# A change to a kernel

A Trainium2 kernel in raw Bass. Each change is traced through the code before it is run; then its result is given, and at the end why.

## The inputs

From the reference program:

~~~python
kernel_name = 'mk_sandwich_d1_jaxref_r8_4d51bd'
~~~

The reference program's inputs, by name, type and shape:

~~~text
L0_attn_x: float32 [4, 512, 128]
L0_attn_Wq: float32 [128, 128]
L0_attn_Wk: float32 [128, 128]
L0_attn_Wv: float32 [128, 128]
L0_attn_Wo: float32 [128, 128]
L0_ffn_w_ln1: float32 [128]
L0_ffn_Wq: float32 [128, 1024]
L0_ffn_Wkva: float32 [128, 48]
L0_ffn_Wkvb: float32 [16, 512]
L0_ffn_Wo: float32 [1024, 128]
L0_ffn_w_ln2: float32 [128]
L0_ffn_Wgate: float32 [128, 8]
L0_ffn_expert_bias: float32 [8]
L0_ffn_Wg: float32 [8, 128, 64]
L0_ffn_Wu: float32 [8, 128, 64]
L0_ffn_Wd: float32 [8, 64, 128]
L0_ffn_sWg: float32 [1, 128, 64]
L0_ffn_sWu: float32 [1, 128, 64]
L0_ffn_sWd: float32 [1, 64, 128]
~~~

## The kernel

This version passes the check below. Parts that the changes do not touch are left out, as marked.

~~~python
from contextlib import ExitStack
import concourse.bass as bass
from concourse import mybir
F32 = mybir.dt.float32
F32R = mybir.dt.float32r
BF16 = mybir.dt.bfloat16
ALU = mybir.AluOpType
ACT = mybir.ActivationFunctionType
AX = mybir.AxisListType
P = 128
B, T, C = 4, 512, 128
NT = T // P
H = 16
G, HG = 4, 4
D1 = C // H
NOPE, ROPE, LAT = 32, 32, 16
D2 = NOPE + ROPE
DK2 = LAT + ROPE
# ... lines 19 to 24 stand in the diff
UNITS = 10
# ... lines 26 to 30 left out
def first_group(layer, b):
# ... lines 32 to 41 stand in the diff
                 ("combT", 0), ("pairB", 0), ("pairA", 1), ("pairB", 1), ("pairA", 2), ("pairB", 2), ("pairA", 3),
# ... lines 43 to 61 stand in the diff
                ((8, 2), "ropeB", 3), ((8, 3), "load2", 0), ((9, 0), "load2", 1), ((9, 1), "load2", 2),
                ((9, 2), "load2", 3))
# ... lines 64 to 76 stand in the diff
                ((17, 3), "ropeA", 3), ((18, 0), "ropeB", 3), ((21, 0), "load2", 0), ((22, 0), "load2", 1),
                ((23, 0), "load2", 2), ((24, 0), "load2", 3))
    plan += row(0, ((20, 0), "experts_in", 0))
    plan += row(0, ((18, 1), "o2T", 0), ((18, 2), "o2y", 0), ((18, 3), "rms2", 0), ((20, 1), "x3T", 0), ((20, 2), "logit", 0),
# ... lines 81 to 87 stand in the diff
                ((24, 2), "ropeA", 3), ((24, 3), "ropeB", 3), ((25, 0), "load2", 0), ((26, 0), "load2", 1),
# ... lines 89 to 92 left out
    return sorted(plan, key=lambda e: (e[0], e[1]))
# ... lines 94 to 101 stand in the diff
BANK0, NORM0, JOB0, TILE0, TURN_OF = {}, {}, {}, {}, []
_n = [0, 0, 0, 0]
for _, _, _stage, _b, _part in BESIDE:
    BANK0[_stage, _b, _part], NORM0[_stage, _b], JOB0[_stage, _b, _part], TILE0[_stage, _b] = _n
# ... lines 106 to 109 left out
for _, _, _stage, _b, _part in BESIDE:
# ... lines 111 to 113 left out
for _, _, _stage, _b, _ in BESIDE:
# ... lines 115 to 117 left out
def block_program(nc, x, wqkv, wo1, wkva, wq_nope, wq_rope, wkvb, wo2, ln1w, ln2w, wgate, gbias, wgu, wgu_s, wd,
                  wd_s, ident, masks, rope1, ropek, ropeq, rank, expert_rows, out):
    with ExitStack() as ctx:
        def sb(name, shape, dt=F32):
            return ctx.enter_context(nc.sbuf_tensor(name, shape, dt))
        def sem(name):
            return ctx.enter_context(nc.semaphore(name))
        wqkv_sb = sb("wqkv_sb", [P, 5, C])
# ... lines 126 to 134 left out
        ident_sb = sb("ident_sb", [P, P])
        identb = sb("identb", [P, P], BF16)
        maskb = sb("maskb", [P, 2, P], BF16)
        rope1_sb = sb("rope1_sb", [P, 2, T])
        ropek_sb = sb("ropek_sb", [P, 2, T])
        ropeq_sb = sb("ropeq_sb", [P, 2, T])
        rank_sb = sb("rank_sb", [P, NT, E])
        erow = sb("erow", [P, 4, P], F32R)
        half = sb("half", [P, NT])
# ... lines 144 to 154 stand in the diff
        vc = sb("vc", [P, NT, C])
        QS1 = sb("QS1", [P, H, T], BF16)
        KS1 = sb("KS1", [P, H, T], BF16)
        V1 = sb("V1", [P, NT, H, 32])
        QC = sb("QC", [P, 2, 2, T], F32R)
        QS2 = sb("QS2", [P, H, T], F32R)
        K1 = sb("K1", [P, 2, T], F32R)
        K2 = sb("K2", [P, 2, T], F32R)
        V2 = sb("V2", [P, 2, NT, 32])
# ... lines 164 to 174 left out
        mx = sb("mx", [P, NT])
        CT = sb("CT", [P, T], F32R)[:]
# ... lines 177 to 180 left out
        masks_sb = pc_flat[:, 0:2 * P].rearrange("p (a b) -> p a b", a=2)
# ... lines 182 to 185 left out
        HH = q_flat[:, 0:5 * T].rearrange("p (n t) -> p n t", t=T)
# ... lines 187 to 189 left out
        y_c = k_flat[:, 0:T].rearrange("p (t c) -> p t c", t=NT)
# ... lines 191 to 196 left out
        lg, probs, eq, key, s1, s2, comb = (gates[:, k] for k in range(7))
        room1 = sb("room1", [P, 4 * T])
        qp = room1[:, 0:3 * T // 2].bitcast(BF16).rearrange("p (a t) -> p a t", a=3)
        kp = room1[:, 3 * T // 2:3 * T].bitcast(BF16).rearrange("p (a t) -> p a t", a=3)
        xT1 = room1[:, 3 * T:4 * T]
        ON2 = room1[:, 0:2 * T].rearrange("p (t c) -> p t c", t=NT)
        hres = [sb("hres0", [P, NT, C])[:], room1[:, 3 * T:4 * T].rearrange("p (t c) -> p t c", t=NT),
                room1[:, 2 * T:3 * T].rearrange("p (t c) -> p t c", t=NT),
                k_flat[:, T:2 * T].rearrange("p (t c) -> p t c", t=NT)]
        scr_q = nc.dram_tensor("scr_q", [B, 3, P, T], BF16, kind="Internal")
        scr_k = nc.dram_tensor("scr_k", [B, 5, P, T], BF16, kind="Internal")
# ... lines 208 to 217 stand in the diff
        st_ready, exp_done = sem("st_ready"), sem("exp_done")
# ... lines 219 to 226 stand in the diff
        high1, middle1, rest1, low1 = sem("high1"), sem("middle1"), sem("rest1"), sem("low1")
        stored1 = sem("stored1")
        stack1_in = [sem(f"stack1_in{g}") for g in range(G)]
        vc_ready, v1_ready, v2_ready = sem("vc_ready"), sem("v1_ready"), sem("v2_ready")
        k_high, k_low = sem("k_high"), sem("k_low")
        ont_ready, y_ready = sem("ont_ready"), sem("y_ready")
        q_high, q_low = sem("q_high"), sem("q_low")
        q_stored = [sem("q_stored0"), sem("q_stored1")]
        stack2_in = [sem(f"stack2_in{g}") for g in range(G)]
        gate_in, gate_exp, comb_ready, ct_high, ct_low = (sem("gate_in"), sem("gate_exp"), sem("comb_ready"),
# ... lines 237 to 249 stand in the diff
                    if n >= -2:
# ... lines 251 to 255 left out
        @block.sync
        def _(sp):
            x_seq = x.rearrange("(b n p) c -> b p n c", b=B, p=P)
            out_seq = out.rearrange("(b n p) c -> b p n c", b=B, p=P)
# ... lines 260 to 265 stand in the diff
                g = m % G
                sp.wait_ge(m_copied, m + 1)
# ... lines 268 to 270 left out
                else:
                    sp.dma_start(QS2[MROW:MROW + 2, HG * g:HG * g + HG, :].bitcast(F32),
                                 MP[0:2 * HG, m % 2, :]).then_inc(m_stacked[g], 16)
            def ln1(b, _):
                if b == 0:
# ... lines 276 to 289 stand in the diff
                for a in range(3):
                    sp.dma_start(QS1[24 * a:24 * a + 24, heads, :],
                                 scr_q[b].rearrange("a (d h) t -> (a d) h t", h=H)[:, heads, :]).then_inc(stack1_in[g], 16)
# ... lines 293 to 296 left out
                def _(b, part):
                    c = QTILE[stage, b, part]
                    sp.wait_ge(q_low, c + 1)
                    tile = part if stage == "qabs" else 2 + part
                    sp.dma_start(scr_2[b, tile].rearrange("a p t -> p a t"), QC[:, c % 2, :, :].bitcast(F32))\
                      .then_inc(q_stored[c % 2], 16)
                return _
            def load2(b, g):
                tiles = [QTILE["qabs", b, 0], QTILE["qabs", b, 1], QTILE["ropeB", b, g]]
# ... lines 306 to 312 stand in the diff
                for a in range(2):
# ... lines 314 to 323 left out
            def fin(b, _):
                sp.wait_ge(out_ready, b + 1)
                sp.dma_start(out_seq[b], xs[b][:]).then_inc(out_sent, 16)
# ... lines 327 to 330 left out
        def _(pe):
# ... lines 332 to 392 left out
                mm.then_inc(o_turned, 1)
# ... lines 394 to 399 stand in the diff
                        pe.wait_ge(stack2_in[m % G], 96 * (SEQ[m] + 1))
# ... lines 401 to 414 left out
            def turnmax(n, _):
# ... lines 416 to 424 left out
                mm.then_inc(bank_full, 1)
# ... lines 426 to 431 stand in the diff
                        mm = pe.transpose(dst[:, P * t:P * t + P], xn[:, t, :], ident_sb[:])
                    mm.then_inc(bank_full, 1)
                return _
# ... lines 435 to 440 stand in the diff
            def k1(b, _):
# ... lines 442 to 470 left out
                def _(b, part):
                    pe.wait_ge(ont_ready, ready(b))
                    dst = bank(BANK0[stage, b, 0])
                    for t in range(NT):
                        for a, w in enumerate(weights):
                            mm = pe.matmul(dst[:, P * t:P * t + P], ONT[:, a, P * t:P * t + P], w, start=(a == 0),
                                           stop=(a == len(weights) - 1))
                    mm.then_inc(bank_full, 1)
# ... lines 479 to 526 left out
            def y3(b, _):
                pe.wait_ge(h_ready, 5 * (b + 1))
                dst = bank(BANK0["y3", b, 0])
                for t in range(NT):
                    pe.matmul(dst[:, P * t:P * t + P], HH[0:I, 4, P * t:P * t + P], wds_sb, start=True, stop=False)
                    for k in range(4):
# ... lines 533 to 540 stand in the diff
                qabs=qabs, ropeA=ropeA, o2T=o2T,
# ... lines 542 to 544 left out
        def _(act):
            def main(n, hh):
                if 0 <= n < NG:
                    h = HG * (n % G) + hh
                    u = n * UNITS + 5 * (hh // 2) + 2 * (hh % 2)
                    scale = (D1 if LAYER[n] == 1 else D2) ** -0.5
# ... lines 551 to 557 stand in the diff
                           .then_inc(exp_done, 1)
# ... lines 559 to 567 left out
            def full(u):
                act.wait_ge(bank_full, u + 1)
                return ps[:, SIDE + u % 2, :]
# ... lines 571 to 580 left out
                act.sem_inc(bank_read[BANK0["turnmax", m, 0] % 2], 1)
            def take(stage, dst, ready, scale=1.0):
                def _(b, part):
                    src = full(BANK0[stage, b, part])
                    act.activation(dst, src, ACT.Copy, scale=scale).then_inc(ready, 1)
                    act.wait_ge(ready, b + 1)
                    act.sem_inc(bank_read[BANK0[stage, b, part] % 2], 1)
                return _
            def parts1(b, _):
                for k, (stage, parts) in enumerate((("q1", qp), ("k1", kp))):
# ... lines 591 to 598 stand in the diff
                    act.activation(parts[:, 1, :], terms[:, j % 2, 0, :], ACT.Copy).then_inc(middle1, 1)
# ... lines 600 to 605 left out
                act.sem_inc(bank_read[BANK0["v1", b, 0] % 2], 1)
            def turned(stage):
                def _(b, part):
                    for a in range(TAKES[stage][0]):
                        u = BANK0[stage, b, 0] + a
                        src = full(u)
                        act.activation(ONT[:, a, :], src, ACT.Copy).then_inc(ont_ready, 1)
                        act.wait_ge(ont_ready, ONT_AFTER[stage, b] - TAKES[stage][0] + a + 1)
                        act.sem_inc(bank_read[u % 2], 1)
                return _
            def kst2(b, _):
                j = JOB0["kst", b, 0]
                act.wait_ge(whole_ready, j + 1)
# ... lines 619 to 632 stand in the diff
                act.sem_inc(bank_read[BANK0["latv", b, 0] % 2], 1)
# ... lines 634 to 641 left out
            def ropeB(b, part):
# ... lines 643 to 645 left out
                act.activation(QC[:, c % 2, 0, :], whole[:, j % 2, :], ACT.Copy).then_inc(q_high, 1)
# ... lines 647 to 652 stand in the diff
            def tanh(stage):
                def _(b, part):
                    k = 5 * b + (0 if stage == "shared" else part + 1)
                    rows = I if stage == "shared" else P
                    src = full(BANK0[stage, b, part])
                    if k >= 2:
# ... lines 659 to 678 stand in the diff
                    pool.wait_ge(terms_ready, j + 1)
                    pool.tensor_tensor(whole[:, j % 2, :], terms[:, j % 2, 0, :], terms[:, j % 2, 1, :], ALU.add)\
                        .then_inc(whole_ready, 1)
                return _
            def parts1(b, _):
                for k, (stage, parts) in enumerate((("q1", qp), ("k1", kp))):
# ... lines 685 to 690 stand in the diff
                    pool.tensor_tensor(parts[:, 2, :], terms[:, j, 0, :], parts[:, 1, :], ALU.subtract).then_inc(low1, 1)
                    pool.wait_ge(low1, 2 * b + k + 1)
# ... lines 693 to 698 left out
            def ropeB(b, part):
# ... lines 700 to 703 left out
                pool.tensor_tensor(QC[:, c % 2, 1, :], whole[:, j, :], QC[:, c % 2, 0, :].bitcast(F32), ALU.subtract)\
# ... lines 705 to 720 stand in the diff
            def step(ins):
                steps[0] += 1
                ins.then_inc(dve_step, 1)
# ... lines 724 to 745 stand in the diff
            def reduce_fill(n, k, src, dst):
# ... lines 747 to 776 left out
            def divide(n):
# ... lines 778 to 780 left out
                if n % G == 0 and SEQ[n]:
# ... lines 782 to 788 stand in the diff
                   .then_inc(on_ready, 1)
            def main(n, hh):
                if hh == 0 and 2 <= n <= NG + 1:
                    divide(n - 2)
                if n + 2 < NG:
                    maxima(n + 2, hh)
                    if hh == 3:
                        split_max(n + 2)
            def ln1(b, _):
# ... lines 798 to 811 stand in the diff
                    if j >= 2:
# ... lines 813 to 818 stand in the diff
                    dve.sem_inc(terms_ready, 1)
                return _
# ... lines 821 to 828 left out
            def wturn(b, _):
                u = BANK0["wturn", 0, 0]
# ... lines 831 to 860 stand in the diff
                dve.tensor_tensor(K2[0:2 * DK2, b % 2, :], whole[0:2 * DK2, j % 2, :],
                                  K1[0:2 * DK2, b % 2, :].bitcast(F32), ALU.subtract).then_inc(k_low, 1)
# ... lines 863 to 873 left out
            def o2y(b, _):
                u = BANK0["o2y", b, 0]
                dve.tensor_tensor(hres[b], hres[b], full(u).rearrange("p (t c) -> p t c", t=NT), ALU.add)\
# ... lines 877 to 889 stand in the diff
                u = BANK0["logit", b, 0]
                dve.tensor_tensor(lg, full(u)[:, 0:NT * E].rearrange("p (t e) -> p t e", t=NT),
                                  gbias_sb[:].unsqueeze(1).to_broadcast([P, NT, E]), ALU.add).then_inc(bank_read[u % 2], 1)
# ... lines 893 to 914 stand in the diff
                dve.tensor_tensor(CT[32:32 + E, :], full(u)[0:E, :], CT[0:E, :].bitcast(F32), ALU.subtract)\
# ... lines 916 to 918 left out
            def gate(stage):
                def _(b, part):
                    u = BANK0[stage, b, part]
                    k = 5 * b + (0 if stage == "shared" else part + 1)
                    rows, row = (I, 4) if stage == "shared" else (P, part)
                    dve.wait_ge(tanh_ready, k + 1)
                    dve.scalar_tensor_tensor(out=gs[0:rows, :], in0=sg[0:rows, k % 2, :], scalar=1.0,
                                             in1=full(u)[0:rows, :], op0=ALU.add, op1=ALU.mult).then_inc(gated, 1)
                    dve.wait_ge(gated, k + 1)
                    dve.sem_inc(bank_read[u % 2], 1)
                    last = dve.scalar_tensor_tensor(out=HH[0:rows, row, :], in0=gs[0:rows, :], scalar=0.5,
                                                    in1=full(u + 1)[0:rows, :], op0=ALU.mult, op1=ALU.mult)
                    last.then_inc(bank_read[(u + 1) % 2], 1)
                    if stage == "shared":
                        dve.wait_ge(bank_read[(u + 1) % 2], (u + 1) // 2 + 1)
                        dve.sem_inc(h_ready, 1)
                return _
            def pairB(b, part):
# ... lines 937 to 939 left out
                dve.tensor_tensor(HH[:, part, :], HH[:, part, :], full(u), ALU.mult).then_inc(h_ready, 1)
                dve.wait_ge(h_ready, 5 * b + part + 2)
# ... lines 942 to 972 stand in the diff
    masks = np.stack([k_above_q, k_above_q.T], axis=1)
# ... lines 974 to 980 left out
    rope1 = np.stack([cos1[d % half1], np.where(d < half1, -1, 1)[:, None].astype(np.float32) * sin1[d % half1]], axis=1)
    rope1 = np.repeat(rope1, H, axis=0)
# ... lines 983 to 994 left out
    return dict(ident=ident, masks=masks, rope1=rope1, ropek=ropek, ropeq=ropeq, rank=rank, expert_rows=rows)
# ... lines 996 to 1000 left out
    wqkv = np.stack([wq[plain1].T, wq[turned1].T, wk[plain1].T, wk[turned1].T, a["L0_attn_Wv"].T], axis=1)
    kva = a["L0_ffn_Wkva"]
    zeros = np.zeros((C, P - 2 * DK2), kva.dtype)
    turned = np.arange(ROPE) ^ 1
# ... lines 1005 to 1030 left out
~~~

## The check

Each version is built for the chip and then run in the instruction-level simulator with its race detector on. The run must end, and the outputs must be finite and agree with the reference within bounds. A version can fail by a data race, a semaphore race, a deadlock, NaN or inf, wrong values, a read of memory that it has not written, or a refusal by the build. The simulator fills memory that was never written with NaN and refuses most reads of bytes that still belong to an earlier tile.

## Change 1, to the kernel above

~~~diff
--- before.py
+++ after.py
@@ -19,6 +19,7 @@
 E, I = 8, 64
 EPS = 1e-5
 MROW = 96
+TWO_ONES = 1.0 + 0x3F80 / 2.0 ** 23
 NEG = -1e30
 FILLS = 11
 VALUES_AT = ((0, 1), (1, 0), (1, 2), (2, 0))
@@ -32,10 +33,15 @@
     return G * PHASES.index((layer, b))
 def beside():
     def prep1(b, at):
-        names = (("ln1", 0), ("ln1n", 0), ("x1T", 0), ("q1", 0), ("k1", 0), ("parts1", 0), ("store1", 0))
-        return [(*slot, name, b, part) for slot, (name, part) in zip(at, names)]
+        names = ("ln1", "ln1n", "x1T", "q1", "k1", "parts1", "parts1b", "store1")
+        return [(*slot, name, b, 0) for slot, name in zip((*at, at[-1]), names)]
     def row(b, *stages):
-        return [(n, h, name, b, part) for (n, h), name, part in stages]
+        out = []
+        for (n, h), name, part in stages:
+            out.append((n, h, name, b, part))
+            if name in ("o1y", "lna", "route"):
+                out.append((*divmod(HG * n + h + 1, HG), name + "2", b, part))
+        return out
     def experts(b, n, tight):
         k = 4 * n
         order = [("o2T", 0), ("o2y", 0), ("rms2", 0), ("x3T", 0), ("logit", 0), ("shared", 0), ("pairA", 0), ("route", 0),
@@ -43,19 +49,21 @@
                  ("pairB", 3), ("y3", 0), ("fin", 0)]
         slots = ((1, 2, 3, 4, 5, 5, 6, 6, 7, 8, 8, 9, 9, 10, 10, 11, 12, 13) if tight else
                  (1, 2, 3, 4, 5, 6, 7, 7, 8, 9, 10, 11, 12, 13, 14, 15, 16, 17))
-        return [((k + s) // 4, (k + s) % 4, name, b, part) for s, (name, part) in zip(slots, order)]
+        return row(b, *((divmod(k + s, HG), name, part) for s, (name, part) in zip(slots, order)))
     plan = [(n - 1, 1, "turnmax", n, 0) for n in range(NG)]
     pre = -3
-    plan += [(pre, 0, name, 0, 0) for name in ("ln1", "ln1n", "x1T", "q1", "k1", "parts1", "v1", "v1c", "store1")]
+    plan += [(pre, 0, name, 0, 0) for name in ("ln1", "ln1n", "consts", "x1T", "q1", "k1", "parts1", "parts1b", "v1",
+                                                 "v1c", "store1")]
     plan += [(pre, 0, "load1", 0, g) for g in range(G)]
     plan += prep1(1, ((-2, 0), (-2, 1), (-2, 2), (-2, 3), (-1, 0), (-1, 2), (-1, 3)))
     plan += row(1, ((-1, 1), "v1", 0), ((4, 2), "v1c", 0))
     plan += [(1 + g, 0, "load1", 1, g) for g in range(G)]
     plan += row(0, ((0, 2), "wprod", 0), ((0, 3), "wturn", 0))
+    plan += [(part // HG, part % HG, "clear2", 0, part) for part in range(G + 1)]
     plan += prep1(2, ((1, 1), (1, 2), (1, 3), (2, 1), (2, 2), (2, 3), (3, 1)))
     plan += row(2, ((4, 3), "v1", 0), ((8, 2), "v1c", 0))
     plan += [(5 + g, 0, "load1", 2, g) for g in range(G)]
-    plan += row(0, ((5, 1), "o1T", 0), ((5, 2), "o1y", 0), ((5, 3), "lna", 0), ((6, 0), "lnb", 0), ((6, 1), "rms", 0),
+    plan += row(0, ((5, 0), "o1T", 0), ((5, 1), "o1y", 0), ((5, 2), "lna", 0), ((6, 0), "lnb", 0),
                 ((6, 2), "x2T", 0), ((6, 3), "kst", 0), ((7, 0), "latv", 0), ((7, 0), "qabs", 0), ((7, 1), "qabs", 1),
                 ((7, 1), "kst2", 0), ((7, 2), "ropeA", 0), ((7, 3), "ropeB", 0), ((7, 3), "ropeA", 1),
                 ((8, 0), "ropeB", 1), ((8, 0), "ropeA", 2), ((8, 1), "ropeB", 2), ((8, 1), "ropeA", 3),
@@ -64,13 +72,13 @@
     plan += prep1(3, ((8, 3), (9, 0), (9, 1), (9, 2), (9, 3), (10, 1), (10, 2)))
     plan += row(3, ((10, 0), "v1", 0), ((12, 2), "v1c", 0))
     plan += [(12, g, "load1", 3, g) for g in range(G)]
-    plan += row(1, ((9, 2), "o1T", 0), ((10, 3), "o1y", 0), ((11, 0), "lna", 0), ((11, 1), "lnb", 0), ((11, 2), "rms", 0),
+    plan += row(1, ((9, 2), "o1T", 0), ((10, 0), "o1y", 0), ((10, 2), "lna", 0), ((11, 0), "lnb", 0),
                 ((11, 3), "x2T", 0), ((12, 0), "kst", 0), ((12, 1), "latv", 0), ((12, 1), "qabs", 0),
                 ((12, 3), "qabs", 1), ((12, 3), "kst2", 0), ((13, 0), "ropeA", 0), ((13, 1), "ropeB", 0),
                 ((13, 1), "ropeA", 1), ((13, 2), "ropeB", 1), ((13, 2), "ropeA", 2), ((13, 3), "ropeB", 2),
                 ((13, 3), "ropeA", 3), ((14, 0), "ropeB", 3), ((16, 3), "load2", 0), ((17, 0), "load2", 1),
                 ((17, 1), "load2", 2), ((17, 2), "load2", 3))
-    plan += row(2, ((14, 1), "o1T", 0), ((14, 2), "o1y", 0), ((14, 3), "lna", 0), ((15, 0), "lnb", 0), ((15, 1), "rms", 0),
+    plan += row(2, ((13, 2), "o1T", 0), ((13, 3), "o1y", 0), ((14, 0), "lna", 0), ((14, 2), "lnb", 0),
                 ((15, 2), "x2T", 0), ((15, 3), "qabs", 0), ((16, 0), "qabs", 1), ((16, 1), "kst", 0),
                 ((16, 2), "latv", 0), ((16, 2), "kst2", 0), ((17, 0), "ropeA", 0), ((17, 1), "ropeB", 0),
                 ((17, 1), "ropeA", 1), ((17, 2), "ropeB", 1), ((17, 2), "ropeA", 2), ((17, 3), "ropeB", 2),
@@ -81,7 +89,7 @@
                 ((20, 3), "shared", 0), ((21, 0), "pairA", 0), ((21, 0), "route", 0), ((21, 1), "combT", 0),
                 ((21, 2), "pairB", 0), ((22, 2), "pairA", 1), ((22, 3), "pairB", 1), ((23, 1), "pairA", 2),
                 ((23, 2), "pairB", 2), ((23, 3), "pairA", 3), ((24, 0), "pairB", 3), ((24, 3), "y3", 0), ((25, 0), "fin", 0))
-    plan += row(3, ((21, 1), "o1T", 0), ((21, 2), "o1y", 0), ((21, 3), "lna", 0), ((22, 0), "lnb", 0), ((22, 1), "rms", 0),
+    plan += row(3, ((21, 0), "o1T", 0), ((21, 1), "o1y", 0), ((21, 2), "lna", 0), ((22, 0), "lnb", 0),
                 ((22, 2), "x2T", 0), ((22, 3), "qabs", 0), ((23, 0), "qabs", 1), ((23, 1), "ropeA", 0),
                 ((23, 2), "ropeB", 0), ((23, 2), "ropeA", 1), ((23, 3), "ropeB", 1), ((23, 3), "ropeA", 2),
                 ((24, 0), "ropeB", 2), ((24, 1), "kst", 0), ((24, 2), "latv", 0), ((24, 2), "kst2", 0),
@@ -94,8 +102,8 @@
 BESIDE = beside()
 LAST = max(e[0] for e in BESIDE)
 TAKES = {"turnmax": (1, 0, 0, 0), "x1T": (1, 0, 0, 0), "q1": (2, 0, 1, 0), "k1": (2, 0, 1, 0), "v1": (1, 0, 0, 0), "wprod": (2, 0, 0, 0),
-         "wturn": (1, 0, 0, 0), "ln1": (0, 1, 0, 0), "ln1n": (0, 0, 0, 1), "o1T": (1, 0, 0, 0), "o1y": (1, 1, 0, 0),
-         "lna": (0, 1, 0, 0), "lnb": (0, 1, 0, 0), "rms": (0, 0, 0, 1), "x2T": (1, 0, 0, 0), "kst": (2, 0, 1, 0),
+         "wturn": (1, 0, 0, 0), "ln1": (0, 1, 0, 0), "ln1n": (0, 0, 0, 1), "o1T": (1, 0, 0, 0), "o1y": (1, 0, 0, 0), "o1y2": (0, 1, 0, 0),
+         "lna2": (0, 1, 0, 0), "lnb": (0, 0, 0, 1), "x2T": (1, 0, 0, 0), "kst": (2, 0, 1, 0),
          "latv": (1, 0, 0, 0), "qabs": (1, 0, 0, 0), "ropeA": (2, 0, 1, 0), "o2T": (2, 0, 0, 0), "o2y": (1, 1, 0, 0),
          "rms2": (0, 0, 0, 1), "x3T": (1, 0, 0, 0), "logit": (1, 0, 0, 0), "combT": (1, 0, 0, 0), "shared": (2, 0, 0, 0),
          "pairA": (2, 0, 0, 0), "pairB": (1, 0, 0, 0), "y3": (1, 1, 0, 0)}
@@ -144,11 +152,12 @@
         xs = [sb(f"x{b}", [P, NT, C]) for b in range(B)]
         xn = sb("xn", [P, NT, C])
         y_b = sb("y_b", [P, NT, C])
-        stats = [sb(f"stats{k}", [P, NT, 6]) for k in range(3)]
-        mv = [sb(f"mv{k}", [P, NT, 2]) for k in range(3)]
-        ve = [sb(f"ve{k}", [P, NT]) for k in range(3)]
-        sq = [sb(f"sq{k}", [P, NT]) for k in range(3)]
-        rstd = [sb(f"rstd{k}", [P, NT]) for k in range(3)]
+        stats = sb("stats", [P, NT, 6])
+        mv = [sb(f"mv{k}", [P, NT, 2]) for k in range(4)]
+        ve = [sb(f"ve{k}", [P, NT]) for k in range(4)]
+        rstd = [sb(f"rstd{k}", [P, NT]) for k in range(4)]
+        sq = sb("sq", [P, NT])
+        sums = sb("sums", [P, NT])
         xT2 = sb("xT2", [P, T])
         terms = sb("terms", [P, 2, 2, T])
         whole = sb("whole", [P, 2, T])
@@ -208,10 +217,10 @@
         scr_2 = nc.dram_tensor("scr_2", [B, 6, 2, P, T], F32, kind="Internal")
         ps = ctx.enter_context(nc.psum_tensor("ps", [P, 8, T], F32))
         ST0, BK_O, SIDE = 2, 5, 6
-        loaded_first, loaded, x_loaded = sem("loaded_first"), sem("loaded"), sem("x_loaded")
+        loaded_first, loaded_qkv, loaded, x_loaded = sem("loaded_first"), sem("loaded_qkv"), sem("loaded"), sem("x_loaded")
         loaded_late = sem("loaded_late")
         consts_ready, cleared = sem("consts_ready"), sem("cleared")
-        dve_step = sem("dve_step")
+        dve_step, pool_step = sem("dve_step"), sem("pool_step")
         score_fill, fill_read = sem("score_fill"), sem("fill_read")
         m_step, m_copied = sem("m_step"), sem("m_copied")
         m_stacked = [sem(f"m_stacked{g}") for g in range(G)]
@@ -219,8 +228,7 @@
         pv, ot_ready, o_turned, on_ready = sem("pv"), sem("ot_ready"), sem("o_turned"), sem("on_ready")
         bank_full = sem("bank_full")
         bank_read = [sem("bank_read0"), sem("bank_read1")]
-        var_ready, rstd_ready = sem("var_ready"), sem("rstd_ready")
-        xn_ready = sem("xn_ready")
+        var_ready, xn_ready, x1_ready = sem("var_ready"), sem("xn_ready"), sem("x1_ready")
         xT1_ready, xT2_ready, xT3_ready = sem("xT1_ready"), sem("xT2_ready"), sem("xT3_ready")
         terms_ready, whole_ready = sem("terms_ready"), sem("whole_ready")
         job_done = [sem("job_done0"), sem("job_done1")]
@@ -237,13 +245,17 @@
                                                           sem("ct_high"), sem("ct_low"))
         tanh_ready, gated, h_ready = sem("tanh_ready"), sem("gated"), sem("h_ready")
         out_ready, out_sent = sem("out_ready"), sem("out_sent")
-        FIRST_LOADS = ((ident_sb[:], ident[:]), (wqkv_sb[:], wqkv[:]), (rope1_sb[:], rope1[:]), (masks_sb, masks[:]))
+        FIRST_LOADS = ((ident_sb[:], ident[:]), (masks_sb, masks[:]))
+        QKV_LOADS = ((wqkv_sb[:], wqkv[:]), (rope1_sb[:], rope1[:]))
         LOADS = ((wqn_sb, wq_nope[:]), (wo2_sb, wo2[:]), (wkvb_sb, wkvb[:]), (erow_sb, expert_rows[:]),
                  (wo1_sb[:], wo1[:]), (ln1w_sb[:], ln1w[:]), (wkva_sb[:], wkva[:]), (wqr_sb[:], wq_rope[:]),
                  (ropek_sb[:], ropek[:]), (ropeq_sb[:], ropeq[:]), (ln2w_sb[:], ln2w[:]),
                  (wgate_sb[:], wgate[:]), (gbias_sb[:], gbias[:]), (rank_sb[:], rank[:]))
         LATE_LOADS = ((wgu_sb, wgu[:]), (wgus_sb, wgu_s[:]), (wd_sb, wd[:]), (wds_sb, wd_s[:]))
-        ALL_FIRST, ALL_LOADED = 16 * len(FIRST_LOADS), 16 * len(LOADS)
+        STORED1 = 16 * 8
+        ALL_FIRST, ALL_QKV, ALL_LOADED = 16 * len(FIRST_LOADS), 16 * len(QKV_LOADS), 16 * len(LOADS)
+        STACK_ZEROS, CONSTS, EROW, WCO = 1, 2, 3, 4
+        HALF, QUERY_ZEROS, V1_ONES, LAYER2 = 1, 2, 3, 3 + G + 5
         def stream(engine_main, stages):
             for n in range(-3, LAST + 1):
                 for hh in range(HG):
@@ -260,6 +272,8 @@
             sp.dma_start(xs[0][:], x_seq[0]).then_inc(x_loaded, 16)
             for dst, src in FIRST_LOADS:
                 sp.dma_start(dst, src).then_inc(loaded_first, 16)
+            for dst, src in QKV_LOADS:
+                sp.dma_start(dst, src).then_inc(loaded_qkv, 16)
             for dst, src in LOADS:
                 sp.dma_start(dst, src).then_inc(loaded, 16)
             def turnmax(m, _):
@@ -276,14 +290,17 @@
                     for k in range(1, B):
                         sp.dma_start(xs[k][:], x_seq[k]).then_inc(x_loaded, 16)
             def store1(b, _):
-                sp.wait_ge(low1, 2 * (b + 1))
-                sp.dma_start(scr_q[b].rearrange("a p t -> p a t"), qp).then_inc(stored1, 16)
-                sp.dma_start(scr_k[b, 0:3].rearrange("a p t -> p a t"), kp).then_inc(stored1, 16)
-                sp.dma_start(scr_k[b, 3:5].rearrange("a p t -> p a t"), kp[:, 0:2, :]).then_inc(stored1, 16)
+                for a, ready in enumerate((high1, middle1, low1)):
+                    sp.wait_ge(ready, 2 * (b + 1))
+                    sp.dma_start(scr_q[b, a], qp[:, a, :]).then_inc(stored1, 16)
+                    sp.dma_start(scr_k[b, a], kp[:, a, :]).then_inc(stored1, 16)
+                    if a < 2:
+                        sp.dma_start(scr_k[b, 3 + a], kp[:, a, :]).then_inc(stored1, 16)
             def load1(b, g):
-                sp.wait_ge(stored1, 48 * (b + 1))
+                sp.wait_ge(stored1, STORED1 * (b + 1))
                 if b == 0:
-                    sp.wait_ge(consts_ready, 3)
+                    sp.wait_ge(consts_ready, CONSTS)
+                    sp.wait_ge(cleared, QUERY_ZEROS)
                 else:
                     sp.wait_ge(st_ready, UNITS * (first_group(1, b - 1) + g + 1))
                 heads = slice(HG * g, HG * g + HG)
@@ -306,7 +323,7 @@
                 for k in range(2):
                     sp.wait_ge(q_stored[k], 16 * max([c // 2 + 1 for c in tiles if c % 2 == k] + [1]))
                 if b == 0:
-                    sp.wait_ge(cleared, 1)
+                    sp.wait_ge(cleared, LAYER2)
                 else:
                     sp.wait_ge(st_ready, UNITS * (first_group(2, b - 1) + g + 1))
                 heads = slice(HG * g, HG * g + HG)
@@ -394,6 +411,8 @@
             def main(n, hh):
                 if hh == 0 and n + 2 < NG:
                     m = n + 2
+                    if m == 0:
+                        pe.wait_ge(consts_ready, CONSTS)
                     if LAYER[m] == 1:
                         pe.wait_ge(stack1_in[m % G], 96 * (SEQ[m] + 1))
                     else:
@@ -426,6 +445,8 @@
             def turn_tile(stage):
                 def _(b, part):
                     u = BANK0[stage, b, part]
+                    if u == 0:
+                        pe.wait_ge(loaded_first, ALL_FIRST)
                     pe.wait_ge(xn_ready, TURN_OF.index(u) + 1)
                     dst = bank(u)
                     for t in range(NT):
@@ -435,6 +456,8 @@
             def project(u, w, xT, rows=P):
                 pe.matmul(bank(u)[0:rows, :], w, xT, start=True, stop=True).then_inc(bank_full, 1)
             def q1(b, _):
+                if b == 0:
+                    pe.wait_ge(loaded_qkv, ALL_QKV)
                 pe.wait_ge(xT1_ready, b + 1)
                 for k in range(2):
                     project(BANK0["q1", b, 0] + k, wqkv_sb[:, k, :], xT1)
@@ -533,8 +556,6 @@
                         mm = pe.matmul(dst[:, P * t:P * t + P], HH[:, k, P * t:P * t + P], wd_sb[:, k, :], start=False,
                                        stop=(k == 3))
                 mm.then_inc(bank_full, 1)
-            pe.wait_ge(loaded_first, ALL_FIRST)
-            pe.wait_ge(consts_ready, 3)
             stream(main, dict(
                 turnmax=turnmax, x1T=turn_tile("x1T"), q1=q1, k1=k1, v1=v1, wprod=wprod, wturn=wturn, o1T=o1T,
                 o1y=outputs("o1y", lambda b: ONT_AFTER["o1T", b], [wo1_sb[:]]), x2T=turn_tile("x2T"), kst=kst, latv=latv,
@@ -551,7 +572,7 @@
                     if hh == 0 and n >= 2:
                         act.wait_ge(pv, n - 1)
                     if n <= 1 and hh == 0:
-                        act.wait_ge(consts_ready, 5 if n else 1)
+                        act.wait_ge(consts_ready, WCO if n else CONSTS)
                     for k in range(2):
                         act.wait_ge(st_ready, u + k + 1)
                         act.activation(PA[:, h % 8, T * k:T * k + T], ps[:, ST0 + (u + k) % 3, :], ACT.Exp, scale=scale)\
@@ -591,8 +612,9 @@
                     j = JOB0[stage, b, 0]
                     act.wait_ge(whole_ready, j + 1)
                     if b and k == 0:
-                        act.wait_ge(stored1, 48 * b)
+                        act.wait_ge(stored1, STORED1 * b)
                     act.activation(parts[:, 0, :], whole[:, j % 2, :], ACT.Copy).then_inc(high1, 1)
+            def parts1b(b, _):
                 for k, (stage, parts) in enumerate((("q1", qp), ("k1", kp))):
                     j = JOB0[stage, b, 0]
                     act.wait_ge(rest1, 2 * b + k + 1)
@@ -619,14 +641,14 @@
                 if b >= 2:
                     act.wait_ge(st_ready, UNITS * (first_group(2, b - 2) + G))
                 if b == 0:
-                    act.wait_ge(consts_ready, 3)
+                    act.wait_ge(cleared, LAYER2)
                 act.activation(K1[0:2 * DK2, b % 2, :], whole[0:2 * DK2, j % 2, :], ACT.Copy).then_inc(k_high, 1)
             def latv(b, _):
                 src = full(BANK0["latv", b, 0])
                 if b >= 2:
                     act.wait_ge(pv, first_group(2, b - 2) + G)
                 if b == 0:
-                    act.wait_ge(cleared, 2)
+                    act.wait_ge(cleared, LAYER2)
                 act.activation(V2[:, b % 2, :, 0:LAT], src[:, 0:NT * LAT].rearrange("p (t r) -> p t r", t=NT), ACT.Copy)\
                    .then_inc(v2_ready, 1)
                 act.wait_ge(v2_ready, b + 1)
@@ -647,6 +669,14 @@
             def logit(b, _):
                 act.wait_ge(gate_in, b + 1)
                 act.activation(probs, key, ACT.Exp).then_inc(gate_exp, 1)
+            def o1y(b, _):
+                u = BANK0["o1y", b, 0]
+                src = full(u)
+                if b:
+                    act.wait_ge(x1_ready, b)
+                act.activation(y_b[:].rearrange("p t c -> p (t c)"), src, ACT.Copy).then_inc(y_ready, 1)
+                act.wait_ge(y_ready, b + 1)
+                act.sem_inc(bank_read[u % 2], 1)
             def combT(b, _):
                 src = full(BANK0["combT", b, 0])
                 act.activation(CT[0:E, :], src[0:E, :], ACT.Copy).then_inc(ct_high, 1)
@@ -659,20 +689,77 @@
                         act.wait_ge(gated, k - 1)
                     act.activation(sg[0:rows, k % 2, :], src[0:rows, :], ACT.Tanh, scale=0.5).then_inc(tanh_ready, 1)
                 return _
-            act.wait_ge(loaded_first, ALL_FIRST)
             stream(main, dict(
-                turnmax=turnmax, x1T=take("x1T", xT1, xT1_ready), v1=v1, parts1=parts1, o1T=turned("o1T"),
+                turnmax=turnmax, x1T=take("x1T", xT1, xT1_ready), v1=v1, parts1=parts1, parts1b=parts1b,
+                o1T=turned("o1T"), o1y=o1y,
                 x2T=take("x2T", xT2[:], xT2_ready, ln1w_sb[:]), kst2=kst2, latv=latv, qabs=qabs, ropeB=ropeB,
                 o2T=turned("o2T"), x3T=take("x3T", xT3, xT3_ready, ln2w_sb[:]), logit=logit, combT=combT,
                 shared=tanh("shared"), pairA=tanh("pairA")))
         @block.gpsimd
         def _(pool):
-            def power(stage, chain):
-                def _(b, part):
-                    k = NORM0[stage, b]
-                    pool.wait_ge(var_ready, k + 1)
-                    pool.tensor_tensor(rstd[chain][:], ve[chain][:], half[:], ALU.pow).then_inc(rstd_ready, 1)
-                return _
+            steps = [0]
+            def step(ins):
+                steps[0] += 1
+                ins.then_inc(pool_step, 1)
+                pool.wait_ge(pool_step, steps[0])
+            def power(chain):
+                step(pool.tensor_tensor(rstd[chain][:], ve[chain][:], half[:], ALU.pow))
+            def deviation(stage, b, chain):
+                pool.wait_ge(var_ready, NORM0[stage, b] + 1)
+                power(chain)
+            def normalise(dst, src, chain):
+                for t in range(NT):
+                    last = pool.tensor_scalar(dst[:, t, :], src[:, t, :], mv[chain][:, t, 0:1], rstd[chain][:, t:t + 1],
+                                              ALU.subtract, ALU.mult)
+                return last
+            def rescale(dst, src, chain):
+                for t in range(NT):
+                    last = pool.tensor_scalar(dst[:, t, :], src[:, t, :], rstd[chain][:, t:t + 1], None, ALU.mult)
+                return last
+            def tile_free(stage, b):
+                j = TILE0[stage, b]
+                if j:
+                    pool.wait_ge(bank_full, TURN_OF[j - 1] + 1)
+            def ln1n(b, _):
+                deviation("ln1", b, 0)
+                tile_free("ln1n", b)
+                normalise(xn, xs[b], 0).then_inc(xn_ready, 1)
+            def lna(b, _):
+                deviation("o1y2", b, 1)
+                step(normalise(y_b, y_b, 1))
+                pool.tensor_tensor(xs[b][:], xs[b][:], y_b[:], ALU.add).then_inc(x1_ready, 1)
+            def lnb(b, _):
+                deviation("lna2", b, 1)
+                if b == 2:
+                    pool.wait_ge(stored1, STORED1 * B)
+                normalise(hres[b], xs[b], 1)
+                step(pool.tensor_tensor(sq[:], mv[1][:, :, 1], rstd[1][:], ALU.mult))
+                step(pool.tensor_tensor(sq[:], sq[:], rstd[1][:], ALU.mult))
+                step(pool.tensor_scalar(ve[1][:], sq[:], EPS, None, ALU.add))
+                power(1)
+                tile_free("lnb", b)
+                rescale(xn, hres[b], 1).then_inc(xn_ready, 1)
+            def rms2(b, _):
+                deviation("o2y", b, 2)
+                tile_free("rms2", b)
+                rescale(xn, hres[b], 2).then_inc(xn_ready, 1)
+            def fin(b, _):
+                deviation("y3", b, 3)
+                step(normalise(y_c, y_c, 3))
+                pool.tensor_tensor(xs[b][:], xs[b][:], y_c, ALU.add).then_inc(out_ready, 1)
+            def clear(ins, count):
+                ins.then_inc(cleared, 1)
+                pool.wait_ge(cleared, count)
+            def clear2(_, part):
+                if part < G:
+                    clear(pool.memset(QS2[64:P, HG * part:HG * part + HG].bitcast(F32), 0.0), V1_ONES + 1 + part)
+                else:
+                    n = V1_ONES + G
+                    clear(pool.memset(V2[:], 1.0), n + 1)
+                    clear(pool.memset(K1[:].bitcast(F32), 0.0), n + 2)
+                    clear(pool.memset(K2[:].bitcast(F32), 0.0), n + 3)
+                    clear(pool.memset(CT.bitcast(F32), 0.0), n + 4)
+                    clear(pool.memset(K1[MROW:P].bitcast(F32), 1.0), n + 5)
             def add_terms(stage):
                 def _(b, part):
                     j = JOB0[stage, b, part]
@@ -685,6 +772,7 @@
                     j = JOB0[stage, b, 0] % 2
                     pool.wait_ge(high1, 2 * b + k + 1)
                     pool.tensor_tensor(terms[:, j, 0, :], whole[:, j, :], parts[:, 0, :], ALU.subtract).then_inc(rest1, 1)
+            def parts1b(b, _):
                 for k, (stage, parts) in enumerate((("q1", qp), ("k1", kp))):
                     j = JOB0[stage, b, 0] % 2
                     pool.wait_ge(middle1, 2 * b + k + 1)
@@ -705,16 +793,12 @@
                     .then_inc(q_low, 1)
                 pool.wait_ge(q_low, c + 1)
                 pool.sem_inc(job_done[j], 1)
-            pool.memset(V1[:], 1.0)
-            pool.memset(V2[:], 1.0)
-            pool.memset(half[:], -0.5).then_inc(cleared, 1)
-            pool.wait_ge(cleared, 1)
-            pool.memset(QS2[64:P].bitcast(F32), 0.0).then_inc(cleared, 1)
-            pool.wait_ge(cleared, 2)
+            clear(pool.memset(half[:], -0.5), HALF)
+            clear(pool.memset(QS1[64:P].bitcast(F32), 0.0), QUERY_ZEROS)
+            clear(pool.memset(V1[:], 1.0), V1_ONES)
             stream(lambda n, hh: None, dict(
-                ln1=power("ln1", 0), q1=add_terms("q1"), k1=add_terms("k1"), parts1=parts1, v1c=v1c,
-                o1y=power("o1y", 1), lna=power("lna", 1), lnb=power("lnb", 1), kst=add_terms("kst"),
-                ropeA=add_terms("ropeA"), ropeB=ropeB, o2y=power("o2y", 2), y3=power("y3", 2)))
+                clear2=clear2, ln1n=ln1n, q1=add_terms("q1"), k1=add_terms("k1"), parts1=parts1, parts1b=parts1b, v1c=v1c,
+                lna=lna, lnb=lnb, kst=add_terms("kst"), ropeA=add_terms("ropeA"), ropeB=ropeB, rms2=rms2, fin=fin))
         @block.vector
         def _(dve):
             steps = [0]
@@ -724,22 +808,13 @@
                 dve.wait_ge(dve_step, steps[0])
             def moments(src, chain):
                 for t in range(NT):
-                    last = dve.bn_stats(stats[chain][:, t, :], src[:, t, :])
+                    last = dve.bn_stats(stats[:, t, :], src[:, t, :])
                 step(last)
                 for t in range(NT):
-                    last = dve.bn_aggr(mv[chain][:, t, :], stats[chain][:, t, :])
+                    last = dve.bn_aggr(mv[chain][:, t, :], stats[:, t, :])
                 step(last)
             def layer_var(chain):
                 dve.tensor_scalar(ve[chain][:], mv[chain][:, :, 1], EPS, None, ALU.add).then_inc(var_ready, 1)
-            def normalise(dst, src, chain):
-                for t in range(NT):
-                    last = dve.tensor_scalar(dst[:, t, :], src[:, t, :], mv[chain][:, t, 0:1], rstd[chain][:, t:t + 1],
-                                             ALU.subtract, ALU.mult)
-                return last
-            def rescale(dst, src, chain):
-                for t in range(NT):
-                    last = dve.tensor_scalar(dst[:, t, :], src[:, t, :], rstd[chain][:, t:t + 1], None, ALU.mult)
-                return last
             def full(u):
                 dve.wait_ge(bank_full, u + 1)
                 return ps[:, SIDE + u % 2, :]
@@ -782,7 +857,7 @@
                     stage = "o1T" if LAYER[n] == 1 else "o2T"
                     dve.wait_ge(bank_full, BANK0[stage, SEQ[n] - 1, 0] + TAKES[stage][0])
                 if n == first_group(2, 0):
-                    dve.wait_ge(stored1, 48 * B)
+                    dve.wait_ge(stored1, STORED1 * B)
                 step(dve.reciprocal(rec[:], bank[:, :, :, w]))
                 dve.tensor_tensor(on[:].rearrange("p t (h d) -> p t h d", h=H)[:, :, HG * (n % G):HG * (n % G) + HG, :],
                                   bank[:, :, :, 0:w], rec[:].unsqueeze(3).to_broadcast([P, NT, HG, w]), ALU.mult)\
@@ -798,14 +873,12 @@
                 dve.wait_ge(x_loaded, 16 if b == 0 else 16 * B)
                 moments(xs[b], 0)
                 layer_var(0)
-            def tile_free(stage, b):
-                j = TILE0[stage, b]
-                if j:
-                    dve.wait_ge(bank_full, TURN_OF[j - 1] + 1)
-            def ln1n(b, _):
-                dve.wait_ge(rstd_ready, NORM0["ln1", b] + 1)
-                tile_free("ln1n", b)
-                normalise(xn, xs[b], 0).then_inc(xn_ready, 1)
+            def consts(b, _):
+                dve.wait_ge(loaded_first, ALL_FIRST)
+                dve.tensor_copy(identb[:], ident_sb[:])
+                dve.tensor_copy(maskb[:], masks_sb)
+                dve.wait_ge(consts_ready, STACK_ZEROS)
+                dve.memset(KS1[MROW:P].bitcast(F32), TWO_ONES).then_inc(consts_ready, 1)
             def rotation(stage, table):
                 def _(b, part):
                     u, j = BANK0[stage, b, part], JOB0[stage, b, part]
@@ -813,6 +886,8 @@
                         dve.wait_ge(job_done[j % 2], j // 2)
                     for k in range(2):
                         src = full(u + k)
+                        if u == BANK0["q1", 0, 0] and k == 0:
+                            dve.wait_ge(loaded_qkv, ALL_QKV)
                         last = dve.tensor_tensor(terms[:, j % 2, k, :], src, table[:, k, :], ALU.mult)
                         last.then_inc(bank_read[(u + k) % 2], 1)
                     dve.wait_ge(bank_read[(u + 1) % 2], (u + 1) // 2 + 1)
@@ -831,30 +906,14 @@
                 dve.tensor_copy(wco_sb[:].rearrange("p a b -> p (a b)"), full(u)[:, 0:2 * P]).then_inc(bank_read[u % 2], 1)
                 dve.wait_ge(bank_read[u % 2], u // 2 + 1)
                 dve.sem_inc(consts_ready, 1)
-            def o1y(b, _):
-                u = BANK0["o1y", b, 0]
-                dve.tensor_copy(y_b[:].rearrange("p t c -> p (t c)"), full(u)).then_inc(bank_read[u % 2], 1)
-                dve.wait_ge(bank_read[u % 2], u // 2 + 1)
+            def o1y2(b, _):
+                dve.wait_ge(y_ready, b + 1)
                 moments(y_b, 1)
                 layer_var(1)
-            def lna(b, _):
-                dve.wait_ge(rstd_ready, NORM0["o1y", b] + 1)
-                step(normalise(y_b, y_b, 1))
-                step(dve.tensor_tensor(xs[b][:], xs[b][:], y_b[:], ALU.add))
+            def lna2(b, _):
+                dve.wait_ge(x1_ready, b + 1)
                 moments(xs[b], 1)
                 layer_var(1)
-            def lnb(b, _):
-                dve.wait_ge(rstd_ready, NORM0["lna", b] + 1)
-                if b == 2:
-                    dve.wait_ge(stored1, 48 * B)
-                normalise(hres[b], xs[b], 1)
-                step(dve.tensor_tensor(sq[1][:], mv[1][:, :, 1], rstd[1][:], ALU.mult))
-                step(dve.tensor_tensor(sq[1][:], sq[1][:], rstd[1][:], ALU.mult))
-                dve.tensor_scalar(ve[1][:], sq[1][:], EPS, None, ALU.add).then_inc(var_ready, 1)
-            def rms(b, _):
-                dve.wait_ge(rstd_ready, NORM0["lnb", b] + 1)
-                tile_free("rms", b)
-                rescale(xn, hres[b], 1).then_inc(xn_ready, 1)
             def kst2(b, _):
                 j = JOB0["kst", b, 0]
                 dve.wait_ge(k_high, b + 1)
@@ -877,13 +936,9 @@
                    .then_inc(bank_read[u % 2], 1)
                 dve.wait_ge(bank_read[u % 2], u // 2 + 1)
                 moments(hres[b], 2)
-                step(dve.tensor_tensor(sq[2][:], mv[2][:, :, 0], mv[2][:, :, 0], ALU.mult))
-                dve.scalar_tensor_tensor(out=ve[2][:], in0=sq[2][:], scalar=EPS, in1=mv[2][:, :, 1], op0=ALU.add,
+                step(dve.tensor_tensor(sums[:], mv[2][:, :, 0], mv[2][:, :, 0], ALU.mult))
+                dve.scalar_tensor_tensor(out=ve[2][:], in0=sums[:], scalar=EPS, in1=mv[2][:, :, 1], op0=ALU.add,
                                          op1=ALU.add).then_inc(var_ready, 1)
-            def rms2(b, _):
-                dve.wait_ge(rstd_ready, NORM0["o2y", b] + 1)
-                tile_free("rms2", b)
-                rescale(xn, hres[b], 2).then_inc(xn_ready, 1)
             def wide(v):
                 return v[:].unsqueeze(2).to_broadcast([P, NT, E])
             def logit(b, _):
@@ -893,22 +948,23 @@
                 dve.wait_ge(bank_read[u % 2], u // 2 + 1)
                 step(dve.tensor_reduce(mx[:], lg, AX.X, ALU.max))
                 dve.tensor_tensor(key, lg, wide(mx), ALU.subtract).then_inc(gate_in, 1)
+            def choose(prob, chosen):
+                step(dve.tensor_reduce(mx[:], prob, AX.X, ALU.max))
+                step(dve.tensor_tensor(eq, prob, wide(mx), ALU.is_ge))
+                step(dve.tensor_tensor(key, eq, rank_sb[:], ALU.mult))
+                step(dve.tensor_reduce(mx[:], key, AX.X, ALU.max))
+                step(dve.tensor_tensor(chosen, key, wide(mx), ALU.is_equal))
             def route(b, _):
                 dve.wait_ge(gate_exp, b + 1)
-                for prob, chosen in ((probs, s1), (lg, s2)):
-                    step(dve.tensor_reduce(mx[:], prob, AX.X, ALU.max))
-                    step(dve.tensor_tensor(eq, prob, wide(mx), ALU.is_ge))
-                    step(dve.tensor_tensor(key, eq, rank_sb[:], ALU.mult))
-                    step(dve.tensor_reduce(mx[:], key, AX.X, ALU.max))
-                    step(dve.tensor_tensor(chosen[:], key, wide(mx), ALU.is_equal))
-                    if chosen is s1:
-                        step(dve.scalar_tensor_tensor(out=lg, in0=s1, scalar=-2.0, in1=probs, op0=ALU.mult,
-                                                      op1=ALU.add))
+                choose(probs, s1)
+                step(dve.scalar_tensor_tensor(out=lg, in0=s1, scalar=-2.0, in1=probs, op0=ALU.mult, op1=ALU.add))
+            def route2(b, _):
+                choose(lg, s2)
                 step(dve.tensor_tensor(s1, s1, s2, ALU.add))
                 step(dve.tensor_tensor(s2, probs, s1, ALU.mult))
                 step(dve.tensor_reduce(mx[:], s2, AX.X, ALU.add))
-                step(dve.reciprocal(sq[2][:], mx[:]))
-                dve.tensor_tensor(comb, s2, wide(sq[2]), ALU.mult).then_inc(comb_ready, 1)
+                step(dve.reciprocal(sums[:], mx[:]))
+                dve.tensor_tensor(comb, s2, wide(sums), ALU.mult).then_inc(comb_ready, 1)
             def combT(b, _):
                 u = BANK0["combT", b, 0]
                 dve.wait_ge(ct_high, b + 1)
@@ -942,31 +998,19 @@
                 dve.sem_inc(bank_read[u % 2], 1)
             def y3(b, _):
                 u = BANK0["y3", b, 0]
+                if b:
+                    dve.wait_ge(out_ready, b)
                 dve.tensor_tensor(y_c, hres[b], full(u).rearrange("p (t c) -> p t c", t=NT), ALU.add)\
                    .then_inc(bank_read[u % 2], 1)
                 dve.wait_ge(bank_read[u % 2], u // 2 + 1)
-                moments(y_c, 2)
-                layer_var(2)
-            def fin(b, _):
-                dve.wait_ge(rstd_ready, NORM0["y3", b] + 1)
-                step(normalise(y_c, y_c, 2))
-                dve.tensor_tensor(xs[b][:], xs[b][:], y_c, ALU.add).then_inc(out_ready, 1)
-            dve.wait_ge(loaded_first, ALL_FIRST)
-            dve.tensor_copy(identb[:], ident_sb[:])
-            dve.tensor_copy(maskb[:], masks_sb)
-            dve.memset(QS1[64:P].bitcast(F32), 0.0)
-            dve.memset(KS1[64:P].bitcast(F32), 0.0)
-            dve.memset(K1[:].bitcast(F32), 0.0)
-            dve.memset(K2[:].bitcast(F32), 0.0)
-            dve.memset(CT.bitcast(F32), 0.0).then_inc(consts_ready, 1)
-            dve.wait_ge(consts_ready, 1)
-            dve.memset(KS1[MROW:P], 1.0).then_inc(consts_ready, 1)
-            dve.memset(K1[MROW:P].bitcast(F32), 1.0).then_inc(consts_ready, 1)
+                moments(y_c, 3)
+                layer_var(3)
+            dve.memset(KS1[64:P].bitcast(F32), 0.0).then_inc(consts_ready, 1)
             stream(main, dict(
-                ln1=ln1, ln1n=ln1n, q1=rotation("q1", rope1_sb), k1=rotation("k1", rope1_sb), wprod=wprod, wturn=wturn,
-                o1y=o1y, lna=lna, lnb=lnb, rms=rms, kst=rotation("kst", ropek_sb), kst2=kst2, qabs=qabs,
-                ropeA=rotation("ropeA", ropeq_sb), o2y=o2y, rms2=rms2, logit=logit, route=route, combT=combT,
-                shared=gate("shared"), pairA=gate("pairA"), pairB=pairB, y3=y3, fin=fin))
+                ln1=ln1, consts=consts, q1=rotation("q1", rope1_sb), k1=rotation("k1", rope1_sb), wprod=wprod, wturn=wturn,
+                o1y2=o1y2, lna2=lna2, kst=rotation("kst", ropek_sb), kst2=kst2, qabs=qabs,
+                ropeA=rotation("ropeA", ropeq_sb), o2y=o2y, logit=logit, route=route, route2=route2, combT=combT,
+                shared=gate("shared"), pairA=gate("pairA"), pairB=pairB, y3=y3))
 def _constants(np):
     ident = np.eye(P, dtype=np.float32)
     k_above_q = np.triu(np.full((P, P), NEG, np.float32), 1)
~~~

### Trace

1. Hunks in order.
- `TWO_ONES` is added.
- `prep1` gets `parts1b`. `row` emits `o1y2`, `lna2` and `route2` one slot later. `experts` goes through `row`.
- The plan gains `consts` and `clear2`, loses `rms`, and moves the o1T/o1y/lna/lnb slots.
- `TAKES` is re-keyed. `mv`/`ve`/`rstd` become 4 chains; `stats`, `sq` and `sums` are single.
- New semaphores are `loaded_qkv`, `pool_step` and `x1_ready`; `rstd_ready` goes. Loads are split.
- `store1` issues 8 DMAs and `STORED1` is 128. `consts_ready` and `cleared` are renumbered.
- PE and ACT lose their leading waits. ACT takes the o1y copy. GpSimd takes normalise, rescale, fin and the clears. DVE keeps the moments, `consts` and the routing halves.

2. The constant. fp32 0x3F803F80 has exponent 127 and mantissa 0x003F80, so it equals 1 + 0x3F80/2^23, exact in fp32. Each bf16 half is 0x3F80 = 1.0. `KS1[MROW:P].bitcast(F32)` covers rows 96..127, as before.

3. `consts_ready`. The DVE memset of `KS1[64:P]` gives 1; `consts` waits for 1 and its memset gives 2 = `CONSTS`. Its two copies precede that increment in the strict-FIFO DVE queue. `wturn` does one `sem_inc`, and the old total was 5 with 3 from the preamble, so two later increments now end at 4 = `WCO`. Lines 821 to 828 hold the other one, and any literal wait in omitted PE lines cannot be checked.

4. Removed leading waits. PE: `x1T(0)` has u = 0, since ln1, ln1n and consts take no bank, and it waits for `loaded_first` 32. `q1(0)` waits for `loaded_qkv` 32. k1 and v1 follow on the same queue. `main` at n = -2 waits for `CONSTS` before any score with `maskb` or `identb`. DVE `rotation` waits for `loaded_qkv` before `rope1_sb`. ACT reads no constant at -3 in printed stages. It overwrites the PC region holding masks only after `CONSTS` at n = 0, and the n = 1 wait is `WCO`.

5. `cleared`. half gives 1, QS1 gives 2, V1 gives 3. clear2 parts 0..3 give 4..7 at (0,0)..(0,3). Part 4 at (1,0) gives 8..12, and `LAYER2` = 3+4+5 = 12. Each `clear` waits on its own count, so the K1 ones follow the K1 zeros. Does load1(0) write QS1 before the zeros? `sp.wait_ge(cleared, QUERY_ZEROS)` stands before it. K1 and V2 are first written by ACT after `LAYER2`; K2 follows `k_high`. CT is first written by ACT in combT(0), after ACT already passed `LAYER2` in kst2(0). QS2 is loaded behind `LAYER2`.

6. `store1`. a=0 gives 3 DMAs, a=1 gives 3, a=2 gives 2: 8×16 = 128. Could row 1's increments satisfy `stored1 >= 128` while row 0 is in flight? Row 1's first store needs `high1 >= 4`, and ACT waits for `stored1` 128 before writing it. That also protects `parts[:,0]`; rows 1 and 2 of the split follow through rest1 and middle1. hres[2] overlaps kp and waits for 512.

7. `parts1b`. For row 1, k1 is at (-1,0) and parts1b at (-1,3). Row 2: (2,2) and (3,1). Row 3: (9,3) and (10,2). No other rotation lies between these, and a later one waits for `job_done`. store1 shares the last slot and comes after parts1b in the list, which the stable sort keeps.

8. Norm counts. `NORM0` follows ln1, o1y2, lna2, o2y and y3, which are exactly the stages where DVE increments `var_ready` once. lnb makes its second rstd inside GpSimd: var·rstd², plus EPS, then pow, each in `step`. The value matches the old one. For row 0 the order is o1y (5,1), o1y2 and then lna in (5,2), lna2 (5,3), lnb (6,0). The row's append order puts o1y2 before lna.

9. Chain 1 buffers. lna2 rewrites `mv[1]` only after `x1_ready`, which ends lna's reads. Does o1y2(1) overwrite `mv[1]`/`ve[1]` while lnb(0) uses them? ACT o1y(1) waits for a bank filled at (10,0). PE filled it after x2T(0) at (6,2), which waited for lnb(0)'s `xn_ready`. Rows 1 to 2 are (11,3) before (13,3); rows 2 to 3 are (15,2) before (21,1). `y_b` is rewritten only after `x1_ready >= b`.

10. Other chains. ln1(1) rewrites `mv[0]` after DVE q1(0), which needed x1T(0), hence ln1n(0). Chain 3 and `y_c` are held by `dve.wait_ge(out_ready, b)`. `ve[2]` is rewritten after logit of the earlier row, past its x3T. `stats` is read by stepped `bn_aggr` before reuse.

11. hres[1] shares bytes with xT1. lnb(1) at (11,0) writes it, and v1(3) at (10,0) reads xT1 on PE. o1y(1) is also at (10,0), but row(3) is appended earlier, so v1(3) is first. The Trainium skill's TensorE page has matmuls complete in program order, so o1y(1)'s `bank_full` covers v1(3).

12. xn. Writers ln1n, lnb and rms2 pair with x1T, x2T and x3T in visible slots: lnb(0) (6,0)/(6,2), ln1n(3) (9,0)/(9,1), lnb(1) (11,0)/(11,3), lnb(2) (14,2)/(15,2), lnb(3) (22,0)/(22,2). The remaining experts placements are in omitted lines.

13. Routing. route2 precedes combT in both slot tables (6, then 7 and 7; or 7, then 8 and 8) by append order. `mx`, `key` and `lg` are stepped; `sums` is used only on DVE.

14. GpSimd legality. All its new operands are SBUF; the Trainium skill forbids it PSUM, and the PSUM copy of o1y went to ACT. Pointer scalars are [P,1] fp32. In its normalise and rescale ops its cores each keep their own partitions, and dependent small ops are stepped.

15. Early o1T. o1T(0) at (5,0) needs divide(3), which DVE runs in main(5,0). Can PE stand in o1T before it has issued the turn of group 3? The turn's slot is in omitted lines. DVE runs divide before maxima at hh = 0, while PE fills scores for the same group in that slot. A turn placed after hh = 0 would tend to stall the older code as well, and the last `VALUES_AT` entry is (2,0). This points to a turn ahead of the stage, though the printed lines do not prove it.

16. Weighing. No printed line gives a race or a count that cannot be met, and the space shrinks. The riskiest new access is lnb(1) writing hres[1] over xT1, closed by PE order in step 11. The residual risk is a deadlock from the earlier o1T slots or an unseen `consts_ready` wait. The forecast is a pass.

Verdict before the run: it passes the check (chance of passing: 82 in 100).

### Result

The version failed with a semaphore race.

~~~text
SemaphoreRace: SP (I-71) increments semaphore 103:x_loaded from 16 to 32 and is not ordered after DVE (I-6935)'s wait for it >= 16, which can be met by SP (I-52) (incremented it to 16) and also by this update: on hardware the wait may pass after either.
~~~

## Trying a fix

I-52 is SP's load of `xs[0]`, which takes `x_loaded` from 0 to 16; I-71 is the first load in SP's `ln1(0)`, 2 + 2 + 14 loads later. Nothing printed makes SP wait between them. DVE's `ln1(0)` waits for 16, which I-71's increments can help to meet while I-52 is still in flight. The change removed DVE's leading `dve.wait_ge(loaded_first, ALL_FIRST)`, which likely supplied the order before: those loads stand behind that of `xs[0]` in SP's queue. A repair must order I-71 after DVE's wait or after I-52's full increment. An SP wait for 16 before the loop gives the latter and keeps DVE's early start. `loaded_first` and `loaded_qkv` are awaited only at their totals, so they need no such line.

~~~diff
--- before.py
+++ after.py
@@ -288,4 +288,5 @@
             def ln1(b, _):
                 if b == 0:
+                    sp.wait_ge(x_loaded, 16)
                     for k in range(1, B):
                         sp.dma_start(xs[k][:], x_seq[k]).then_inc(x_loaded, 16)
~~~

Only the load of `xs[0]` can raise `x_loaded` to 16 before SP passes its new wait, so the three later loads are ordered after the increment that DVE counted. The wait depends on a load already issued and cannot deadlock; the total of 64 and all space stay the same. The remaining risk is a second fault behind this early one, in the moved stages, the renumbered `consts_ready` or left-out lines. Chance of passing: 76 in 100.

The patched version passed the check.

The run confirms that one SP wait closes the race and that no fault behind it fails the check; the patched version was not run on a chip. This is a cure, and DVE keeps its early start. It gives up the overlap of the other three `x` loads with the load of `xs[0]`. The "must" of the try leaves out other repairs, such as a semaphore of its own for the load of `xs[0]`. The order that the removed wait can have supplied is not one of the two that the try names: it held back DVE alone, not SP's later loads.

## Why change 1 failed

An increment that a wait does not count is safe if it is ordered after the wait, or after the increments that the wait counted. DVE's threshold of 16 in row 0 had neither order: the four loads share `x_loaded`, and consecutive DMAs on one queue may be in flight together.

The same loads also stand in the passing kernel. There DVE's leading `loaded_first` wait came first. It did not hold back SP, but the Trainium skill's DMA page says that an engine's semaphore increment lands only after its earlier writes. If the loads used the same engines, `xs[0]` had landed by then. That this kept the check quiet is likely, not run.

A chip could be harmed without it. By the same page, a later DMA's early engine completions can fill the count of an earlier one, so `bn_stats` could read stale parts of `xs[0]`. The 18 loads between may make this unlikely but do not exclude it (not run on a chip).

The trace in hindsight. No step visited `dve.wait_ge(x_loaded, 16 if b == 0 else 16 * B)`. Step 4, on removed leading waits, goes through PE and ACT. For DVE it checks only `rotation`, and it never lists what now runs without `dve.wait_ge(loaded_first, ALL_FIRST)` ahead of it. Step 3 reads `consts`, where that wait now stands, but does not mention it, and `ln1` stands before `consts` in the plan. Step 10 looks at `ln1` only for `mv[0]`. So the statement in step 16 that no printed line gives a race is false: the loads and DVE's wait are all printed.

Step 6 put exactly the right question to `stored1`, whether later increments could meet an earlier threshold, but it was not put to `x_loaded`. The four increments of 16 against a wait for 16, with `for k in range(1, B)` directly under `if b == 0:`, would have shown it. The deadlock doubt in step 15 had no part in the result, and the patched version passes with the early o1T slots unchanged.

To carry over. When a leading wait is removed or moved, recheck each later wait on that engine whose threshold is below the total of several DMAs sharing its semaphore. A partial count is sound if the later DMAs are ordered after the wait, or after the increments that it counted.
